# A change to a kernel

A Trainium2 kernel in Tile. Each change is traced through the code before it is run; then its result is given, and at the end why.

## The inputs

The reference program's inputs, by name, type and shape:

~~~text
x: float32 [1, 384, 384, 128]
L0_conv_norm_g: float32 [128]
L0_conv_norm_b: float32 [128]
L0_conv_Wl: float32 [128, 128]
L0_conv_bl: float32 [128]
L0_conv_Wlg: float32 [128, 128]
L0_conv_blg: float32 [128]
L0_conv_Wr: float32 [128, 128]
L0_conv_br: float32 [128]
L0_conv_Wrg: float32 [128, 128]
L0_conv_brg: float32 [128]
L0_conv_onorm_g: float32 [128]
L0_conv_onorm_b: float32 [128]
L0_conv_Wout: float32 [128, 128]
L0_conv_bout: float32 [128]
L0_conv_Wg: float32 [128, 128]
L0_conv_bg: float32 [128]
L1_conv_W_left: float32 [128, 128]
L1_conv_b_left: float32 [128]
L1_conv_W_right: float32 [128, 128]
L1_conv_b_right: float32 [128]
L1_conv_W_gate: float32 [128, 128]
L1_conv_b_gate: float32 [128]
L1_conv_W_eq: float32 [128, 128]
L1_conv_b_eq: float32 [128]
L1_conv_W_out: float32 [128, 128]
L1_conv_b_out: float32 [128]
L1_conv_ln_scale: float32 [128]
L1_conv_ln_bias: float32 [128]
~~~

## The kernel

This version passes the check below.

~~~python
from contextlib import ExitStack
import concourse.bass as bass
import concourse.tile as tile
from concourse import mybir
from concourse.masks import make_identity
from concourse._compat import with_exitstack
F32 = mybir.dt.float32
AF = mybir.ActivationFunctionType
ALU = mybir.AluOpType
PSUM = bass.MemoryType.PSUM
DRAM = bass.MemoryType.DRAM
P = 128
EPS = 1e-5
@with_exitstack
def triangle_then_gated_row_kernel(ctx: ExitStack, tc: tile.TileContext, a: dict, out: bass.AP):
    nc = tc.nc
    x = a["x"].rearrange("b i j c -> (b i) j c")
    y = out.rearrange("b i j c -> (b i) j c")
    N, _, C = x.shape
    H = a["L0_conv_Wl"].shape[1]
    assert C == P and H == P and N % P == 0
    NB = N // P
    G = 64
    NG = N // G
    XR = 16
    RG = 4
    cpool = ctx.enter_context(tc.tile_pool(name="const", bufs=1))
    dpool = ctx.enter_context(tc.tile_pool(name="scratch", bufs=1, space=DRAM))
    lr_d = dpool.tile([H, N, N, 2], F32, name="lr_d")
    core_d = dpool.tile([N, H, N], F32, name="core_d")
    def const(shape, name):
        return cpool.tile(shape, F32, tag=name, name=name)
    def load(dst, src):
        nc.sync.dma_start(out=dst, in_=src)
    def column(name):
        t = const([P, 1], "col_" + name)
        load(t, a[name].rearrange("(p o) -> p o", o=1))
        return t
    def matrix(name):
        t = const([P, P], "mat_" + name)
        load(t, a[name])
        return t
    ident = const([P, P], "ident")
    make_identity(nc, ident)
    avg = const([P, P], "avg")
    nc.vector.memset(avg, 1.0 / P)
    mhalf = const([P, XR], "mhalf")
    nc.vector.memset(mhalf, -0.5)
    wcat = const([P, 4 * H], "wcat")
    bcat = const([1, 4 * H], "bcat")
    for n, (w, b) in enumerate((("Wl", "bl"), ("Wr", "br"), ("Wlg", "blg"), ("Wrg", "brg"))):
        load(wcat[:, n * H:(n + 1) * H], a["L0_conv_" + w])
        load(bcat[:, n * H:(n + 1) * H], a["L0_conv_" + b].rearrange("(o h) -> o h", o=1))
    g0, b0 = column("L0_conv_norm_g"), column("L0_conv_norm_b")
    go, bo = column("L0_conv_onorm_g"), column("L0_conv_onorm_b")
    wout0, bout0 = matrix("L0_conv_Wout"), column("L0_conv_bout")
    wg0, bg0 = matrix("L0_conv_Wg"), column("L0_conv_bg")
    wleft, bleft = matrix("L1_conv_W_left"), column("L1_conv_b_left")
    weq, beq = matrix("L1_conv_W_eq"), column("L1_conv_b_eq")
    wright, bright = matrix("L1_conv_W_right"), column("L1_conv_b_right")
    wgate, bgate = matrix("L1_conv_W_gate"), column("L1_conv_b_gate")
    wout1, bout1 = matrix("L1_conv_W_out"), column("L1_conv_b_out")
    lns, lnb = const([P, C], "lns"), const([P, C], "lnb")
    load(lns, a["L1_conv_ln_scale"].partition_broadcast(P))
    load(lnb, a["L1_conv_ln_bias"].partition_broadcast(P))
    wz = const([P, 4 * H], "wz")
    wc = const([P, C], "wc")
    bz = const([P, 1], "bz")
    with tc.tile_pool(name="prep", bufs=1) as pp, tc.tile_pool(name="prep_ps", bufs=1, space=PSUM) as ps:
        d = pp.tile([P, 1], F32, name="d")
        nc.vector.tensor_sub(d, b0, g0)
        m1 = pp.tile([P, P], F32, name="m1")
        nc.vector.tensor_scalar(m1, avg, d, None, ALU.mult)
        p1 = ps.tile([P, 4 * H], F32, name="p1")
        nc.tensor.matmul(p1, lhsT=m1, rhs=wcat, start=True, stop=False)
        nc.tensor.matmul(p1, lhsT=avg[0:1, :], rhs=bcat, start=False, stop=True)
        nc.vector.scalar_tensor_tensor(wz, wcat, g0, p1, ALU.mult, ALU.add)
        m2 = pp.tile([P, P], F32, name="m2")
        nc.vector.tensor_scalar(m2, avg, go, -1.0, ALU.mult, ALU.mult)
        p2 = ps.tile([P, C], F32, name="p2")
        nc.tensor.matmul(p2, lhsT=m2, rhs=wout0, start=True, stop=True)
        nc.vector.scalar_tensor_tensor(wc, wout0, go, p2, ALU.mult, ALU.add)
        p3 = ps.tile([P, 1], F32, name="p3")
        nc.tensor.matmul(p3, lhsT=wout0, rhs=bo, start=True, stop=True)
        nc.vector.tensor_add(bz, p3, bout0)
        nc.vector.tensor_add(wleft, wleft, weq)
        nc.vector.tensor_add(bleft, bleft, beq)
        nc.vector.tensor_scalar(bright, bright, float(N), None, ALU.mult)
    with tc.tile_pool(name="p1x", bufs=3) as xp, tc.tile_pool(name="p1lr", bufs=2) as lrp, \
         tc.tile_pool(name="p1w", bufs=3) as wp, \
         tc.tile_pool(name="p1t", bufs=2, space=PSUM) as tps, \
         tc.tile_pool(name="p1p", bufs=3, space=PSUM) as pps:
        chunks = [(ig, kb, c) for ig in range(NG) for kb in range(NB) for c in range(G // XR)]
        loaded = {}
        def load_chunk(n):
            if n < len(chunks):
                ig, kb, c = chunks[n]
                i0 = ig * G + c * XR
                xt = xp.tile([P, XR, C], F32, tag="xt", name="xt")
                load(xt, x[i0:i0 + XR, kb * P:(kb + 1) * P, :].rearrange("i k c -> k i c"))
                loaded[n] = xt
        load_chunk(0)
        load_chunk(1)
        lr = None
        for n, (ig, kb, c) in enumerate(chunks):
            load_chunk(n + 2)
            xt = loaded.pop(n)
            if c == 0:
                lr = lrp.tile([P, H, G, 2], F32, tag="lr", name="lr")
            st = wp.tile([P, XR, 6], F32, tag="st", name="st")
            mv = wp.tile([P, XR, 2], F32, tag="mv", name="mv")
            rs = wp.tile([P, XR], F32, tag="rs", name="rs")
            for r in range(XR):
                nc.vector.bn_stats(st[:, r, :], xt[:, r, :])
                nc.vector.bn_aggr(mv[:, r, :], st[:, r, :])
            nc.gpsimd.tensor_scalar(rs, mv[:, :, 1], EPS, 1.0, ALU.add, ALU.mult)
            nc.gpsimd.tensor_tensor(rs, rs, mhalf[:, :XR], ALU.pow)
            for q in range(XR // 4):
                z = wp.tile([P, 4, C], F32, tag="z", name="z")
                pt = tps.tile([P, 4, P], F32, tag="pt", name="pt")
                for r in range(4):
                    rr = 4 * q + r
                    nc.vector.tensor_scalar(
                        z[:, r, :], xt[:, rr, :], mv[:, rr, 0:1], rs[:, rr:rr + 1],
                        ALU.subtract, ALU.mult,
                    )
                    nc.tensor.transpose(pt[:, r, :], z[:, r, :], ident)
                zt = wp.tile([P, 4, P], F32, tag="zt", name="zt")
                nc.scalar.activation(zt, pt, AF.Identity, bias=1.0)
                for h2 in range(2):
                    pr = pps.tile([P, 2, 4 * H], F32, tag="pr", name="pr")
                    for r in range(2):
                        nc.tensor.matmul(pr[:, r, :], lhsT=zt[:, 2 * h2 + r, :], rhs=wz, start=True, stop=True)
                    sg = wp.tile([P, 2, 2 * H], F32, tag="sg", name="sg")
                    nc.scalar.activation(sg, pr[:, :, 2 * H:], AF.Sigmoid)
                    i0 = c * XR + 4 * q + 2 * h2
                    nc.vector.tensor_tensor(
                        lr[:, :, i0:i0 + 2, :].rearrange("k h i s -> k i s h"),
                        pr[:, :, :2 * H].rearrange("k i (s h) -> k i s h", s=2),
                        sg.rearrange("k i (s h) -> k i s h", s=2),
                        ALU.mult,
                    )
            if c == G // XR - 1:
                nc.sync.dma_start(
                    out=lr_d[:, kb * P:(kb + 1) * P, ig * G:(ig + 1) * G, :].rearrange("h k i s -> k h (i s)"),
                    in_=lr.rearrange("k h i s -> k h (i s)"),
                )
    with tc.tile_pool(name="p2in", bufs=4) as inp, tc.tile_pool(name="p2out", bufs=3) as op, \
         tc.tile_pool(name="p2ps", bufs=2, space=PSUM) as ps:
        loaded = {}
        def load_h(h):
            if h < H:
                t = inp.tile([P, NB, N, 2], F32, tag="lrh", name="lrh")
                load(t.rearrange("p b i s -> p b (i s)"), lr_d[h].rearrange("(b p) i s -> p b (i s)", p=P))
                loaded[h] = t
        for h in range(3):
            load_h(h)
        for h in range(H):
            load_h(h + 3)
            t = loaded.pop(h)
            pc = ps.tile([P, NB, 512], F32, tag="pc", name="pc")
            ct = op.tile([P, NB, N], F32, tag="ct", name="ct")
            for ib in range(NB):
                for kb in range(NB):
                    nc.tensor.matmul(
                        pc[:, ib, :N], lhsT=t[:, kb, ib * P:(ib + 1) * P, 0], rhs=t[:, kb, :, 1],
                        start=(kb == 0), stop=(kb == NB - 1),
                    )
                if ib % 2 == 0:
                    nc.vector.tensor_copy(ct[:, ib, :], pc[:, ib, :N])
                else:
                    nc.scalar.copy(ct[:, ib, :], pc[:, ib, :N])
            nc.sync.dma_start(out=core_d[:, h, :].rearrange("(b p) j -> p b j", p=P), in_=ct)
    with tc.tile_pool(name="p3in", bufs=3) as inp, tc.tile_pool(name="p3out", bufs=2) as op, \
         tc.tile_pool(name="p3w", bufs=3) as wp, tc.tile_pool(name="p3s", bufs=4) as sp, \
         tc.tile_pool(name="p3ps", bufs=8, space=PSUM) as ps:
        def bank(name):
            return ps.tile([P, 512], F32, tag="bank", name=name)
        def work(name):
            return wp.tile([P, N], F32, tag=name, name=name)
        def norm_stats(src):
            st = sp.tile([P, NB, 6], F32, tag="st", name="st")
            mv = sp.tile([P, NB, 2], F32, tag="mv", name="mv")
            rs = sp.tile([P, NB], F32, tag="rs", name="rs")
            for b in range(NB):
                nc.vector.bn_stats(st[:, b, :], src[:, b * P:(b + 1) * P])
                nc.vector.bn_aggr(mv[:, b, :], st[:, b, :])
            nc.gpsimd.tensor_scalar(rs, mv[:, :, 1], EPS, 1.0, ALU.add, ALU.mult)
            nc.gpsimd.tensor_tensor(rs, rs, mhalf[:, :NB], ALU.pow)
            return mv, rs
        loaded = {}
        def load_rows(i0):
            if i0 < N:
                xt = inp.tile([P, RG, NB, C], F32, tag="xt", name="xt")
                load(xt, x[i0:i0 + RG].rearrange("i (b p) c -> p i b c", p=P))
                ct = inp.tile([P, RG, N], F32, tag="ct", name="ct")
                load(ct, core_d[i0:i0 + RG].rearrange("i h j -> h i j"))
                loaded[i0] = xt, ct
        def row(xt, ct, yt):
            pxt, pcn, pr = bank("pxt"), bank("pcn"), bank("pr")
            for b in range(NB):
                s = slice(b * P, (b + 1) * P)
                nc.tensor.transpose(pxt[:, s], xt[:, b, :], ident)
                nc.tensor.transpose(pcn[:, s], ct[:, s], ident)
            for b in range(NB):
                s = slice(b * P, (b + 1) * P)
                nc.tensor.matmul(pr[:, s], lhsT=ct[:, s], rhs=wc, start=True, stop=True)
            xT = work("xT")
            sums = sp.tile([P, 2], F32, tag="sums", name="sums")
            nc.scalar.activation(xT, pxt[:, :N], AF.Identity, accum_out=sums[:, 0:1])
            pg = bank("pg")
            nc.tensor.matmul(pg[:, :N], lhsT=wg0, rhs=xT, start=True, stop=True)
            gT = work("gT")
            nc.scalar.activation(gT, pg[:, :N], AF.Sigmoid, bias=bg0)
            mv, rs = norm_stats(pcn)
            v = work("v")
            pvt = bank("pvt")
            for b in range(NB):
                s = slice(b * P, (b + 1) * P)
                nc.scalar.activation(v[:, s], pr[:, s], AF.Identity, scale=rs[:, b:b + 1])
                nc.tensor.transpose(pvt[:, s], v[:, s], ident)
            gz = work("gz")
            nc.vector.scalar_tensor_tensor(
                gz, pvt[:, :N], bz, gT, ALU.add, ALU.mult, accum_out=sums[:, 1:2]
            )
            x1T = work("x1T")
            nc.gpsimd.tensor_tensor(x1T, gz, xT, ALU.add)
            tot = sp.tile([P, 1], F32, tag="tot", name="tot")
            nc.gpsimd.tensor_tensor(tot, sums[:, 0:1], sums[:, 1:2], ALU.add)
            pl, pg2, psum = bank("pl"), bank("pg2"), bank("psum")
            nc.tensor.matmul(psum[:, 0:1], lhsT=wright, rhs=tot, start=True, stop=True)
            nc.tensor.matmul(pg2[:, :N], lhsT=wgate, rhs=x1T, start=True, stop=True)
            nc.tensor.matmul(pl[:, :N], lhsT=wleft, rhs=x1T, start=True, stop=True)
            rsum = sp.tile([P, 1], F32, tag="rsum", name="rsum")
            nc.vector.tensor_add(rsum, psum[:, 0:1], bright)
            wo = wp.tile([P, C], F32, tag="wo", name="wo")
            nc.gpsimd.tensor_scalar(wo, wout1, rsum, 1.0, ALU.mult, ALU.mult)
            g2 = work("g2")
            nc.scalar.activation(g2, pg2[:, :N], AF.Sigmoid, bias=bgate)
            u = work("u")
            nc.vector.scalar_tensor_tensor(u, pl[:, :N], bleft, g2, ALU.add, ALU.mult)
            res = work("res")
            nc.gpsimd.tensor_scalar(res, x1T, bout1, 1.0, ALU.add, ALU.mult)
            py = bank("py")
            for b in range(NB):
                s = slice(b * P, (b + 1) * P)
                nc.tensor.matmul(py[:, s], lhsT=u[:, s], rhs=wo, start=True, stop=False)
                nc.tensor.matmul(py[:, s], lhsT=res[:, s], rhs=ident, start=False, stop=True, is_transpose=True)
            mv, rs = norm_stats(py)
            nm = sp.tile([P, NB], F32, tag="nm", name="nm")
            nc.vector.scalar_tensor_tensor(nm, mv[:, :, 0], -1.0, rs, ALU.mult, ALU.mult)
            for b in range(NB):
                s = slice(b * P, (b + 1) * P)
                nc.scalar.activation(yt[:, b, :], py[:, s], AF.Identity, bias=nm[:, b:b + 1], scale=rs[:, b:b + 1])
            nc.gpsimd.tensor_tensor(yt, yt, lns.unsqueeze(1).to_broadcast([P, NB, C]), ALU.mult)
            nc.gpsimd.tensor_tensor(yt, yt, lnb.unsqueeze(1).to_broadcast([P, NB, C]), ALU.add)
        load_rows(0)
        load_rows(RG)
        for i0 in range(0, N, RG):
            load_rows(i0 + 2 * RG)
            xt, ct = loaded.pop(i0)
            yt = op.tile([P, RG, NB, C], F32, tag="yt", name="yt")
            for r in range(RG):
                row(xt[:, r], ct[:, r], yt[:, r])
            nc.sync.dma_start(out=y[i0:i0 + RG].rearrange("i (b p) c -> p i b c", p=P), in_=yt)
_INS = [
    "x",
    "L0_conv_norm_g", "L0_conv_norm_b", "L0_conv_Wl", "L0_conv_bl", "L0_conv_Wlg", "L0_conv_blg",
    "L0_conv_Wr", "L0_conv_br", "L0_conv_Wrg", "L0_conv_brg", "L0_conv_onorm_g", "L0_conv_onorm_b",
    "L0_conv_Wout", "L0_conv_bout", "L0_conv_Wg", "L0_conv_bg",
    "L1_conv_W_left", "L1_conv_b_left", "L1_conv_W_right", "L1_conv_b_right", "L1_conv_W_gate",
    "L1_conv_b_gate", "L1_conv_W_eq", "L1_conv_b_eq", "L1_conv_W_out", "L1_conv_b_out",
    "L1_conv_ln_scale", "L1_conv_ln_bias",
]
def kernel(**inputs):
    import numpy as np
    import concourse.bacc as bacc
    from concourse.bass_utils import run_bass_kernel_spmd
    nc = bacc.Bacc("TRN2", target_bir_lowering=False, num_devices=1)
    arrays, aps = {}, {}
    for name in _INS:
        v = np.ascontiguousarray(inputs[name])
        arrays[f"in_{name}_dram"] = v
        aps[name] = nc.dram_tensor(f"in_{name}_dram", v.shape, mybir.dt.from_np(v.dtype), kind="ExternalInput").ap()
    out = nc.dram_tensor("out_0_dram", inputs["x"].shape, F32, kind="ExternalOutput").ap()
    with tile.TileContext(nc) as tc:
        triangle_then_gated_row_kernel(tc, aps, out)
    r = run_bass_kernel_spmd(nc, [arrays], core_ids=[0])
    return r.results[0]["out_0_dram"]
~~~

## The check

Each version is built for the chip and then run in the instruction-level simulator with its race detector on. The run must end, and the outputs must be finite and agree with the reference within bounds. A version can fail by a data race, a semaphore race, a deadlock, NaN or inf, wrong values, a read of memory that it has not written, or a refusal by the build. The simulator fills memory that was never written with NaN and refuses most reads of bytes that still belong to an earlier tile. Tile gives a tile its slot at its first write; tiles of one tag take their slots in the order in which the code first writes them, while other ready work may be reordered; a deadlock over slots is found when the kernel is built. The race detector takes semaphore waits and drains, with what follows from them, as order. Queue order serves between TensorE's matmuls and transposes, except in the row-tile case below; on another engine it does not order a compute instruction's write after an earlier compute instruction's read, whatever the distance. It also counts as data races, when nothing orders them, two engines on one PSUM bank and 32-partition quadrant, reads included; two matmuls from different row tiles of one tiling mode into one bank and quadrant; and two Pool instructions in which different Q7 cores both read or both write the same 16 partitions, the cores being counted from each operand's start partition. A wait on an engine's compute instruction covers its earlier compute instructions. Most reads of SBUF or PSUM bytes last written under another tensor's name are refused, padding included.

## Change 1, to the kernel above

~~~diff
--- before.py
+++ after.py
@@ -91,7 +91,8 @@
          tc.tile_pool(name="p1t", bufs=2, space=PSUM) as tps, \
          tc.tile_pool(name="p1p", bufs=3, space=PSUM) as pps:
         chunks = [(ig, kb, c) for ig in range(NG) for kb in range(NB) for c in range(G // XR)]
-        loaded = {}
+        NQ = XR // 4
+        loaded, normed = {}, {}
         def load_chunk(n):
             if n < len(chunks):
                 ig, kb, c = chunks[n]
@@ -99,52 +100,70 @@
                 xt = xp.tile([P, XR, C], F32, tag="xt", name="xt")
                 load(xt, x[i0:i0 + XR, kb * P:(kb + 1) * P, :].rearrange("i k c -> k i c"))
                 loaded[n] = xt
-        load_chunk(0)
-        load_chunk(1)
-        lr = None
-        for n, (ig, kb, c) in enumerate(chunks):
-            load_chunk(n + 2)
-            xt = loaded.pop(n)
-            if c == 0:
-                lr = lrp.tile([P, H, G, 2], F32, tag="lr", name="lr")
-            st = wp.tile([P, XR, 6], F32, tag="st", name="st")
-            mv = wp.tile([P, XR, 2], F32, tag="mv", name="mv")
-            rs = wp.tile([P, XR], F32, tag="rs", name="rs")
-            for r in range(XR):
-                nc.vector.bn_stats(st[:, r, :], xt[:, r, :])
+        lr = {}
+        def stats(n, q):
+            if n >= len(chunks):
+                return
+            if q == 0:
+                normed[n] = [wp.tile(s, F32, tag=t, name=t) for t, s in
+                             (("st", [P, XR, 6]), ("mv", [P, XR, 2]), ("rs", [P, XR]))]
+            st, mv, rs = normed[n]
+            for r in range(4 * q, 4 * q + 4):
+                nc.vector.bn_stats(st[:, r, :], loaded[n][:, r, :])
                 nc.vector.bn_aggr(mv[:, r, :], st[:, r, :])
-            nc.gpsimd.tensor_scalar(rs, mv[:, :, 1], EPS, 1.0, ALU.add, ALU.mult)
-            nc.gpsimd.tensor_tensor(rs, rs, mhalf[:, :XR], ALU.pow)
-            for q in range(XR // 4):
-                z = wp.tile([P, 4, C], F32, tag="z", name="z")
-                pt = tps.tile([P, 4, P], F32, tag="pt", name="pt")
-                for r in range(4):
-                    rr = 4 * q + r
-                    nc.vector.tensor_scalar(
-                        z[:, r, :], xt[:, rr, :], mv[:, rr, 0:1], rs[:, rr:rr + 1],
-                        ALU.subtract, ALU.mult,
-                    )
-                    nc.tensor.transpose(pt[:, r, :], z[:, r, :], ident)
-                zt = wp.tile([P, 4, P], F32, tag="zt", name="zt")
-                nc.scalar.activation(zt, pt, AF.Identity, bias=1.0)
-                for h2 in range(2):
-                    pr = pps.tile([P, 2, 4 * H], F32, tag="pr", name="pr")
-                    for r in range(2):
-                        nc.tensor.matmul(pr[:, r, :], lhsT=zt[:, 2 * h2 + r, :], rhs=wz, start=True, stop=True)
-                    sg = wp.tile([P, 2, 2 * H], F32, tag="sg", name="sg")
-                    nc.scalar.activation(sg, pr[:, :, 2 * H:], AF.Sigmoid)
-                    i0 = c * XR + 4 * q + 2 * h2
-                    nc.vector.tensor_tensor(
-                        lr[:, :, i0:i0 + 2, :].rearrange("k h i s -> k i s h"),
-                        pr[:, :, :2 * H].rearrange("k i (s h) -> k i s h", s=2),
-                        sg.rearrange("k i (s h) -> k i s h", s=2),
-                        ALU.mult,
-                    )
-            if c == G // XR - 1:
+            if q == NQ - 1:
+                nc.gpsimd.tensor_scalar(rs, mv[:, :, 1], EPS, 1.0, ALU.add, ALU.mult)
+                nc.gpsimd.tensor_tensor(rs, rs, mhalf[:, :XR], ALU.pow)
+        def front(n, q):
+            xt, (_, mv, rs) = loaded[n], normed[n]
+            z = wp.tile([P, 4, C], F32, tag="z", name="z")
+            pt = tps.tile([P, 4, P], F32, tag="pt", name="pt")
+            for r in range(4):
+                rr = 4 * q + r
+                nc.vector.tensor_scalar(
+                    z[:, r, :], xt[:, rr, :], mv[:, rr, 0:1], rs[:, rr:rr + 1], ALU.subtract, ALU.mult
+                )
+                nc.tensor.transpose(pt[:, r, :], z[:, r, :], ident)
+            zt = wp.tile([P, 4, P], F32, tag="zt", name="zt")
+            nc.scalar.activation(zt, pt, AF.Identity, bias=1.0)
+            return zt
+        def back(n, q, zt):
+            ig, kb, c = chunks[n]
+            if c == 0 and q == 0:
+                lr[ig, kb] = lrp.tile([P, H, G, 2], F32, tag="lr", name="lr")
+            t = lr[ig, kb]
+            for h2 in range(2):
+                pr = pps.tile([P, 2, 4 * H], F32, tag="pr", name="pr")
+                for r in range(2):
+                    nc.tensor.matmul(pr[:, r, :], lhsT=zt[:, 2 * h2 + r, :], rhs=wz, start=True, stop=True)
+                sg = wp.tile([P, 2, 2 * H], F32, tag="sg", name="sg")
+                nc.scalar.activation(sg, pr[:, :, 2 * H:], AF.Sigmoid)
+                i0 = c * XR + 4 * q + 2 * h2
+                nc.vector.tensor_tensor(
+                    t[:, :, i0:i0 + 2, :].rearrange("k h i s -> k i s h"),
+                    pr[:, :, :2 * H].rearrange("k i (s h) -> k i s h", s=2),
+                    sg.rearrange("k i (s h) -> k i s h", s=2),
+                    ALU.mult,
+                )
+            if c == G // XR - 1 and q == NQ - 1:
                 nc.sync.dma_start(
                     out=lr_d[:, kb * P:(kb + 1) * P, ig * G:(ig + 1) * G, :].rearrange("h k i s -> k h (i s)"),
-                    in_=lr.rearrange("k h i s -> k h (i s)"),
-                )
+                    in_=lr.pop((ig, kb)).rearrange("k h i s -> k h (i s)"),
+                )
+        for n in range(3):
+            load_chunk(n)
+        for q in range(NQ):
+            stats(0, q)
+        steps = [(n, q) for n in range(len(chunks)) for q in range(NQ)]
+        zt = front(*steps[0])
+        for k, (n, q) in enumerate(steps):
+            ahead = front(*steps[k + 1]) if k + 1 < len(steps) else None
+            back(n, q, zt)
+            stats(n + 1, q)
+            zt = ahead
+            if q == NQ - 1:
+                del loaded[n], normed[n]
+                load_chunk(n + 3)
     with tc.tile_pool(name="p2in", bufs=4) as inp, tc.tile_pool(name="p2out", bufs=3) as op, \
          tc.tile_pool(name="p2ps", bufs=2, space=PSUM) as ps:
         loaded = {}
@@ -171,24 +190,17 @@
                 else:
                     nc.scalar.copy(ct[:, ib, :], pc[:, ib, :N])
             nc.sync.dma_start(out=core_d[:, h, :].rearrange("(b p) j -> p b j", p=P), in_=ct)
-    with tc.tile_pool(name="p3in", bufs=3) as inp, tc.tile_pool(name="p3out", bufs=2) as op, \
+    with tc.tile_pool(name="p3in", bufs=3) as inp, tc.tile_pool(name="p3out", bufs=3) as op, \
          tc.tile_pool(name="p3w", bufs=3) as wp, tc.tile_pool(name="p3s", bufs=4) as sp, \
-         tc.tile_pool(name="p3ps", bufs=8, space=PSUM) as ps:
+         tc.tile_pool(name="p3ps", bufs=4, space=PSUM) as ps, \
+         tc.tile_pool(name="p3ps2", bufs=2, space=PSUM) as ps2:
         def bank(name):
             return ps.tile([P, 512], F32, tag="bank", name=name)
         def work(name):
             return wp.tile([P, N], F32, tag=name, name=name)
-        def norm_stats(src):
-            st = sp.tile([P, NB, 6], F32, tag="st", name="st")
-            mv = sp.tile([P, NB, 2], F32, tag="mv", name="mv")
-            rs = sp.tile([P, NB], F32, tag="rs", name="rs")
-            for b in range(NB):
-                nc.vector.bn_stats(st[:, b, :], src[:, b * P:(b + 1) * P])
-                nc.vector.bn_aggr(mv[:, b, :], st[:, b, :])
-            nc.gpsimd.tensor_scalar(rs, mv[:, :, 1], EPS, 1.0, ALU.add, ALU.mult)
-            nc.gpsimd.tensor_tensor(rs, rs, mhalf[:, :NB], ALU.pow)
-            return mv, rs
-        loaded = {}
+        cols = [slice(b * P, (b + 1) * P) for b in range(NB)]
+        loaded, rows = {}, {}
+        yts = {}
         def load_rows(i0):
             if i0 < N:
                 xt = inp.tile([P, RG, NB, C], F32, tag="xt", name="xt")
@@ -196,73 +208,106 @@
                 ct = inp.tile([P, RG, N], F32, tag="ct", name="ct")
                 load(ct, core_d[i0:i0 + RG].rearrange("i h j -> h i j"))
                 loaded[i0] = xt, ct
-        def row(xt, ct, yt):
-            pxt, pcn, pr = bank("pxt"), bank("pcn"), bank("pr")
+        def block_stats(mv, src):
+            st = sp.tile([P, NB, 6], F32, tag="st", name="st")
             for b in range(NB):
-                s = slice(b * P, (b + 1) * P)
-                nc.tensor.transpose(pxt[:, s], xt[:, b, :], ident)
-                nc.tensor.transpose(pcn[:, s], ct[:, s], ident)
-            for b in range(NB):
-                s = slice(b * P, (b + 1) * P)
-                nc.tensor.matmul(pr[:, s], lhsT=ct[:, s], rhs=wc, start=True, stop=True)
-            xT = work("xT")
-            sums = sp.tile([P, 2], F32, tag="sums", name="sums")
-            nc.scalar.activation(xT, pxt[:, :N], AF.Identity, accum_out=sums[:, 0:1])
-            pg = bank("pg")
-            nc.tensor.matmul(pg[:, :N], lhsT=wg0, rhs=xT, start=True, stop=True)
-            gT = work("gT")
-            nc.scalar.activation(gT, pg[:, :N], AF.Sigmoid, bias=bg0)
-            mv, rs = norm_stats(pcn)
-            v = work("v")
-            pvt = bank("pvt")
-            for b in range(NB):
-                s = slice(b * P, (b + 1) * P)
-                nc.scalar.activation(v[:, s], pr[:, s], AF.Identity, scale=rs[:, b:b + 1])
-                nc.tensor.transpose(pvt[:, s], v[:, s], ident)
-            gz = work("gz")
-            nc.vector.scalar_tensor_tensor(
-                gz, pvt[:, :N], bz, gT, ALU.add, ALU.mult, accum_out=sums[:, 1:2]
-            )
-            x1T = work("x1T")
-            nc.gpsimd.tensor_tensor(x1T, gz, xT, ALU.add)
-            tot = sp.tile([P, 1], F32, tag="tot", name="tot")
-            nc.gpsimd.tensor_tensor(tot, sums[:, 0:1], sums[:, 1:2], ALU.add)
-            pl, pg2, psum = bank("pl"), bank("pg2"), bank("psum")
-            nc.tensor.matmul(psum[:, 0:1], lhsT=wright, rhs=tot, start=True, stop=True)
-            nc.tensor.matmul(pg2[:, :N], lhsT=wgate, rhs=x1T, start=True, stop=True)
-            nc.tensor.matmul(pl[:, :N], lhsT=wleft, rhs=x1T, start=True, stop=True)
-            rsum = sp.tile([P, 1], F32, tag="rsum", name="rsum")
-            nc.vector.tensor_add(rsum, psum[:, 0:1], bright)
-            wo = wp.tile([P, C], F32, tag="wo", name="wo")
-            nc.gpsimd.tensor_scalar(wo, wout1, rsum, 1.0, ALU.mult, ALU.mult)
-            g2 = work("g2")
-            nc.scalar.activation(g2, pg2[:, :N], AF.Sigmoid, bias=bgate)
-            u = work("u")
-            nc.vector.scalar_tensor_tensor(u, pl[:, :N], bleft, g2, ALU.add, ALU.mult)
-            res = work("res")
-            nc.gpsimd.tensor_scalar(res, x1T, bout1, 1.0, ALU.add, ALU.mult)
-            py = bank("py")
-            for b in range(NB):
-                s = slice(b * P, (b + 1) * P)
-                nc.tensor.matmul(py[:, s], lhsT=u[:, s], rhs=wo, start=True, stop=False)
-                nc.tensor.matmul(py[:, s], lhsT=res[:, s], rhs=ident, start=False, stop=True, is_transpose=True)
-            mv, rs = norm_stats(py)
-            nm = sp.tile([P, NB], F32, tag="nm", name="nm")
-            nc.vector.scalar_tensor_tensor(nm, mv[:, :, 0], -1.0, rs, ALU.mult, ALU.mult)
-            for b in range(NB):
-                s = slice(b * P, (b + 1) * P)
-                nc.scalar.activation(yt[:, b, :], py[:, s], AF.Identity, bias=nm[:, b:b + 1], scale=rs[:, b:b + 1])
-            nc.gpsimd.tensor_tensor(yt, yt, lns.unsqueeze(1).to_broadcast([P, NB, C]), ALU.mult)
-            nc.gpsimd.tensor_tensor(yt, yt, lnb.unsqueeze(1).to_broadcast([P, NB, C]), ALU.add)
+                nc.vector.bn_stats(st[:, b, :], src[:, cols[b]])
+                nc.vector.bn_aggr(mv[:, b, :], st[:, b, :])
+        def tick(t):
+            r0, r1, r2, r3, r4 = (rows.get(t - d) for d in range(5))
+            mv = sp.tile([P, 2, NB, 2], F32, tag="mv", name="mv")
+            rs = sp.tile([P, 2, NB], F32, tag="rs", name="rs")
+            if r1:
+                pg = bank("pg")
+                nc.tensor.matmul(pg[:, :N], lhsT=wg0, rhs=r1["xT"], start=True, stop=True)
+                gT = work("gT")
+                nc.scalar.activation(gT, pg[:, :N], AF.Sigmoid, bias=bg0)
+            if r3:
+                py = ps2.tile([P, 512], F32, tag="py", name="py")
+                for s in cols:
+                    nc.tensor.matmul(py[:, s], lhsT=r3["u"][:, s], rhs=r3["wo"], start=True, stop=False)
+                    nc.tensor.matmul(
+                        py[:, s], lhsT=r3["res"][:, s], rhs=ident, start=False, stop=True, is_transpose=True
+                    )
+                block_stats(mv[:, 1], py)
+                r3.update(py=py, mv=mv, rs=rs)
+            if r2:
+                pl, pg2 = bank("pl"), bank("pg2")
+                nc.tensor.matmul(pl[:, N:N + 1], lhsT=wright, rhs=r2["tot"], start=True, stop=True)
+                nc.tensor.matmul(pg2[:, :N], lhsT=wgate, rhs=r2["x1T"], start=True, stop=True)
+                nc.tensor.matmul(pl[:, :N], lhsT=wleft, rhs=r2["x1T"], start=True, stop=True)
+                g2 = work("g2")
+                nc.scalar.activation(g2, pg2[:, :N], AF.Sigmoid, bias=bgate)
+                rsum = sp.tile([P, 1], F32, tag="rsum", name="rsum")
+                nc.vector.tensor_add(rsum, pl[:, N:N + 1], bright)
+                wo = wp.tile([P, C], F32, tag="wo", name="wo")
+                nc.gpsimd.tensor_scalar(wo, wout1, rsum, 1.0, ALU.mult, ALU.mult)
+                res = work("res")
+                nc.vector.tensor_scalar(res, r2["x1T"], bout1, None, ALU.add)
+                u = work("u")
+                nc.vector.scalar_tensor_tensor(u, pl[:, :N], bleft, g2, ALU.add, ALU.mult)
+                r2.update(u=u, wo=wo, res=res)
+            if r0:
+                pxt, pcn = bank("pxt"), bank("pcn")
+                pr = ps2.tile([P, 512], F32, tag="pr", name="pr")
+                for b, s in enumerate(cols):
+                    nc.tensor.transpose(pcn[:, s], r0["c"][:, s], ident)
+                for b, s in enumerate(cols):
+                    nc.tensor.transpose(pxt[:, s], r0["x"][:, b, :], ident)
+                for s in cols:
+                    nc.tensor.matmul(pr[:, s], lhsT=r0["c"][:, s], rhs=wc, start=True, stop=True)
+                xT = work("xT")
+                sums = sp.tile([P, 2], F32, tag="sums", name="sums")
+                nc.scalar.activation(xT, pxt[:, :N], AF.Identity, accum_out=sums[:, 0:1])
+                block_stats(mv[:, 0], pcn)
+                r0.update(xT=xT, sums=sums, pr=pr, rs0=rs)
+            lo, hi = (0 if r0 else 1), (2 if r3 else 1)
+            if lo < hi:
+                nc.gpsimd.tensor_scalar(rs[:, lo:hi], mv[:, lo:hi, :, 1], EPS, 1.0, ALU.add, ALU.mult)
+                nc.gpsimd.tensor_tensor(
+                    rs[:, lo:hi], rs[:, lo:hi], mhalf[:, :(hi - lo) * NB].rearrange("p (a b) -> p a b", b=NB), ALU.pow
+                )
+            if r1:
+                v = work("v")
+                pvt = bank("pvt")
+                for b, s in enumerate(cols):
+                    nc.scalar.activation(v[:, s], r1["pr"][:, s], AF.Identity, scale=r1["rs0"][:, 0, b:b + 1])
+                    nc.tensor.transpose(pvt[:, s], v[:, s], ident)
+                gz, x1T = work("gz"), work("x1T")
+                tot = sp.tile([P, 1], F32, tag="tot", name="tot")
+                nc.vector.scalar_tensor_tensor(
+                    gz, pvt[:, :N], bz, gT, ALU.add, ALU.mult, accum_out=r1["sums"][:, 1:2]
+                )
+                nc.vector.tensor_add(x1T, gz, r1["xT"])
+                nc.vector.tensor_add(tot, r1["sums"][:, 0:1], r1["sums"][:, 1:2])
+                r1.update(x1T=x1T, tot=tot)
+            if r4:
+                mv4, rs4, yt = r4["mv"][:, 1], r4["rs"][:, 1], r4["y"]
+                nm = sp.tile([P, NB], F32, tag="nm", name="nm")
+                nc.vector.scalar_tensor_tensor(nm, mv4[:, :, 0], -1.0, rs4, ALU.mult, ALU.mult)
+                for b, s in enumerate(cols):
+                    nc.scalar.activation(
+                        yt[:, b, :], r4["py"][:, s], AF.Identity, bias=nm[:, b:b + 1], scale=rs4[:, b:b + 1]
+                    )
+                nc.gpsimd.tensor_tensor(yt, yt, lns.unsqueeze(1).to_broadcast([P, NB, C]), ALU.mult)
+                nc.gpsimd.tensor_tensor(yt, yt, lnb.unsqueeze(1).to_broadcast([P, NB, C]), ALU.add)
         load_rows(0)
         load_rows(RG)
-        for i0 in range(0, N, RG):
-            load_rows(i0 + 2 * RG)
-            xt, ct = loaded.pop(i0)
-            yt = op.tile([P, RG, NB, C], F32, tag="yt", name="yt")
-            for r in range(RG):
-                row(xt[:, r], ct[:, r], yt[:, r])
-            nc.sync.dma_start(out=y[i0:i0 + RG].rearrange("i (b p) c -> p i b c", p=P), in_=yt)
+        for t in range(N + 4):
+            if t < N:
+                r = t % RG
+                if r == 0:
+                    load_rows(t + 2 * RG)
+                    xt, ct = loaded.pop(t)
+                    yt = op.tile([P, RG, NB, C], F32, tag="yt", name="yt")
+                    yts[t] = yt
+                rows[t] = {"x": xt[:, r], "c": ct[:, r], "y": yt[:, r]}
+            tick(t)
+            done = t - 4
+            rows.pop(done, None)
+            if done >= 0 and done % RG == RG - 1:
+                i0 = done - RG + 1
+                nc.sync.dma_start(out=y[i0:i0 + RG].rearrange("i (b p) c -> p i b c", p=P), in_=yts.pop(i0))
 _INS = [
     "x",
     "L0_conv_norm_g", "L0_conv_norm_b", "L0_conv_Wl", "L0_conv_bl", "L0_conv_Wlg", "L0_conv_blg",
~~~

### Trace

1. The diff by hunk.
 - Hunk 1: `loaded` becomes `loaded, normed`, and `NQ = XR // 4` = 4 is added.
 - Hunk 2: the phase 1 loop is split into `stats`, `front` and `back`, with a driver over `steps`. It touches tags `xt` (3 slots), `st`, `mv`, `rs`, `z`, `zt`, `sg` (3 each), `lr` (2), and PSUM tags `pt` (2) and `pr` (3).
 - Hunk 3: phase 3 pools. `p3out` goes to 3 bufs, `p3ps` from 8 to 4, and `p3ps2` is new with 2 bufs for each of `py` and `pr`. `norm_stats` is removed.
 - Hunk 4: `row` becomes `tick`, which carries five rows at different stages, and `pl[:, N:N+1]` takes over from the `psum` bank.
 - Hunk 5: the row driver runs `N + 4` ticks.

2. Phase 1, input loads. `load_chunk` runs for 0, 1 and 2 up front, filling the three `xt` slots. At q = 3 of chunk n, `load_chunk(n + 3)` needs the slot of chunk n. Its last reader is `front(n, 3)`, traced at step (n, 2), and the statistics of n are earlier still. `stats(n + 1, q)` finds `loaded[n + 1]` present, since n + 1 was loaded at least one chunk ahead. At the tail, `if n >= len(chunks): return` closes the statistics. Slots of `xt` hold.

3. Phase 1, first trips by hand. The prologue runs `stats(0, 0)` to `stats(0, 3)`. The last of these meets `if q == NQ - 1:` and writes `rs` of chunk 0 with `nc.gpsimd.tensor_scalar(rs, mv[:, :, 1], ...)` and then the power. `zt = front(0, 0)` then reads a written `mv` and `rs`.
 - k = 0, (0, 0): `front(0, 1)`, `back(0, 0)`, `stats(1, 0)`. The last creates `normed[1]` and writes `mv` rows 0 to 3 of chunk 1.
 - k = 1, (0, 1): `front(0, 2)`, `back(0, 1)`, `stats(1, 1)`, which writes `mv` rows 4 to 7.
 - k = 2, (0, 2): `front(0, 3)`, `back(0, 2)`, `stats(1, 2)`, which writes `mv` rows 8 to 11.
 - k = 3, (0, 3): `steps[4]` is (1, 0), so the first call is `front(1, 0)`. Then come `back(0, 3)` and `stats(1, 3)`.

4. Question: who writes `rs` of chunk 1 before `front(1, 0)` reads it? The read is `z[:, r, :], xt[:, rr, :], mv[:, rr, 0:1], rs[:, rr:rr + 1]` for rr = 0 to 3. The `mv` columns were written by `stats(1, 0)` at k = 0. The only writers of `rs` are the two Pool lines under `if q == NQ - 1:`, so they belong to `stats(1, 3)`. That call stands below both `ahead = front(*steps[k + 1])` and `back(n, q, zt)` in the same trip. In the order in which the code is traced, four VectorE instructions read `rs` of chunk 1 before any instruction has written it.

5. Could dependency tracking put the write first? Dependencies follow access history: the read comes first, so the later Pool write is a write after a read and is ordered behind it. Reordering of ready work cannot reverse that. Another source of data is also absent: `normed[1]` holds a fresh `rs` tile, tag `rs`, whose slot comes only with its first write. Nothing puts a value there, and the three-slot tag makes it another slot than chunk 0's.

6. Does this depend on N? `chunks` has NG·NB·4 entries; N = 128 already gives 8. So step (0, 3) always has a successor in the next chunk. The same happens at the end of every chunk but the last, so the fault does not hang on timing or shape.

7. How it shows. The reads name memory of a tile that no instruction has filled. Had the bytes been fresh, the simulator would hold NaN there; had they belonged to an earlier tile, it would refuse. Since the slot is due only at a first write which itself waits for the read, the builder might also stop at the missing slot. The printed lines do not show which form it takes, but the plain fact is a read before any write.

8. Remaining phase 1 places. `lr[ig, kb]` is created at c = 0, q = 0 in `back` and popped at the last step of the group, with two slots. `zt` has at most two live: `ahead` and the one in `back`. `pt` has two slots and is read at once by the activation. `pt` takes 1 bank × 2 and `pr` 2 banks × 3, which is 8 banks, unchanged.

9. Phase 3 PSUM. Tag `bank` has 4 slots, first writes per tick in the order `pg`, `pl`, `pg2`, `pcn`, `pxt`, `pvt`. `pg`'s reader `gT` is traced before `pxt`, and `pl`'s last reader `u` and `pg2`'s reader `g2` before `pvt`. `py` and `pr` live from one tick to the next with 2 slots each, so 4 + 4 = 8 banks. No cycle appears.

10. `pl` holds two groups: column N, then columns 0 to N-1, each with `start=True`. The Trainium skill's PSUM page says such a start clears bits, not data, over the bank. Column N is a finished single matmul and keeps its value. It needs N below 512, and the shape of `x` gives N = 384.

11. Phase 3 slots and edges. `mv` and `rs` are read one tick later with 4 slots; `xT`, `x1T`, `u`, `wo` and `res` live two ticks with 3. At tick 0, lo, hi = 0, 1; in the middle 0, 2; at tick N 1, 2; at tick N + 3 1, 1, so the Pool pair is skipped. There each half of `rs` has its `mv` half written above it. `yt` is first written four ticks after its group starts and stored at tick i0 + 7, which fits 3 slots. `res` on VectorE takes a `[P, 1]` scalar, which the Trainium skill's VectorE page allows.

12. Weighing. The first fault in program order, certain on every schedule, is `front(1, 0)` reading `rs` ahead of `stats(1, 3)`. Nothing in phase 3 comes near it. The forecast is a read of never-written memory; a builder stop over the slot or NaN in an output are the less likely forms of the same fault.

Verdict before the run: it reads memory that it has not written, or goes out of bounds (chance of passing: 3 in 100).

### Result

The version read memory that it had not written, or went out of bounds.

~~~text
RuntimeError: Attempt to read data for sbuf tensor rs_248 (id: 52) accessed memory that's uninitialized
~~~

## Trying a fix

Step 4 found it. The message's `rs_248` (id 52) is likely chunk 1's `rs`, read uninitialized by `front(1, 0)` before `stats(1, 3)`. Each chunk's statistics must be traced before its first `front`, so `stats(n + 1, q)` has to stand above `ahead`.

~~~diff
--- before.py
+++ after.py
@@ -158,7 +158,7 @@
         zt = front(*steps[0])
         for k, (n, q) in enumerate(steps):
+            stats(n + 1, q)
             ahead = front(*steps[k + 1]) if k + 1 < len(steps) else None
             back(n, q, zt)
-            stats(n + 1, q)
             zt = ahead
             if q == NQ - 1:
~~~

At (n, 3) the Pool pair of chunk n + 1 now precedes `front(n + 1, 0)`, and `loaded[n + 1]` is present by then. At most two sets of `st`, `mv` and `rs` are live in three slots, and no tile is added. The remaining risk is phase 3, which the failed run may never have reached: its `rs` halves each follow their `mv` half, and its banks total eight. No second fault is apparent there, so a pass is likely. Chance of passing: 89 in 100.

The patched version passed the check.

The pass bears out that chunk 1's `rs` was unwritten at its read; the patched version was not run on a chip. The patch cures the fault. It keeps `front` one step ahead of `back`, but at (n, 3) `front(n + 1, 0)` now follows the Pool pair of chunk n + 1 directly, with no `back` between them. For q = 0 to 2 the move was not needed. The two runs differ in this move alone; no phase 3 hunk was tested alone.

## Why change 1 failed

The code's traced order puts the Pool write after the read, and the dependency that Tile draws from that order keeps it there. The message supplies the refusal of unwritten bytes. In the first kernel the same two Pool lines stood above the `q` loop of their own chunk.

A chip, not run, would be harmed: the code scales `z` by leftover SBUF bytes in place of the reciprocal deviation.

The trace in hindsight. Steps 3 and 4 decided it, and they hold. Step 1 miscounts: it lists five hunks where the diff prints four, its hunks 4 and 5 being one. Step 5 rightly ruled out a reordering that would save the read. Step 7 left the form open: the message settles that the program was built and that an SBUF read was refused as uninitialized. Step 10 rested on N below 512; the patched version passed with `pl[:, N:N + 1]` unchanged.

To carry over. When a loop is software-pipelined, list the calls in traced order across the boundary between outer iterations, and check that each value the lookahead call reads is written above that call, above all one finished only in the last inner step.
